# A change to a kernel

A Trainium2 kernel in raw Bass. Each change is traced through the code before it is run; then its result is given, and at the end why.

## The inputs

From the reference program:

~~~python
kernel_name = 'mk_gnn_resnorm_d4_gnn_r16_5b4d64'
~~~

The reference program's inputs, by name, type and shape:

~~~text
x: float32 [3125, 256]
src: int32 [100000]
dst: int32 [100000]
edge_attr_4: float32 [100000, 4]
edge_attr_8: float32 [100000, 8]
edge_weight: float32 [100000]
node_vec: float32 [3125]
L0_gnn_Wq: float32 [256, 256]
L0_gnn_bq: float32 [256]
L0_gnn_Wk: float32 [256, 256]
L0_gnn_bk: float32 [256]
L0_gnn_Wv: float32 [256, 256]
L0_gnn_bv: float32 [256]
L0_gnn_Wt: float32 [2, 8]
L0_gnn_bt: float32 [8]
L0_gnn_Wo: float32 [256, 256]
L0_gnn_bo: float32 [256]
L1_gnn_w1_s: float32 [64, 64]
L1_gnn_w1_v: float32 [64, 64]
L1_gnn_wsc_s: float32 [64, 64]
L1_gnn_wsc_v: float32 [64, 64]
L1_gnn_w2_s: float32 [128, 64]
L1_gnn_w2_v: float32 [128, 64]
L1_gnn_fc_w1: float32 [8, 64]
L1_gnn_fc_w2: float32 [64, 64]
L1_gnn_fc_w3: float32 [64, 256]
L1_gnn_g_s: float32 [64]
L1_gnn_g_v: float32 [64]
L2_gnn_Wq: float32 [256, 256]
L2_gnn_bq: float32 [256]
L2_gnn_Wk: float32 [256, 256]
L2_gnn_bk: float32 [256]
L2_gnn_Wv: float32 [256, 256]
L2_gnn_bv: float32 [256]
L2_gnn_Wo: float32 [256, 256]
L2_gnn_bo: float32 [256]
L3_gnn_W1: float32 [256, 256]
L3_gnn_b1: float32 [256]
L3_gnn_W2: float32 [256, 256]
L3_gnn_b2: float32 [256]
~~~

## The kernel

This version passes the check below. Parts that the changes do not touch are left out, as marked.

~~~python
from contextlib import ExitStack
import numpy as np
import concourse.bass as bass
from concourse import mybir
F32 = mybir.dt.float32
I32 = mybir.dt.int32
BF16 = mybir.dt.bfloat16
ALU = mybir.AluOpType
ACT = mybir.ActivationFunctionType
AX = mybir.AxisListType
P = 128
N_NODES = 3125
N_EDGES = 100000
D = 256
H = 8
DH = D // H
HC = DH + 1
AC = H * HC
MUL = 64
# ... lines 20 to 25 left out
Q = 4
# ... lines 27 to 34 left out
CREDIT = U
class Macro:
    def __init__(self, i, off, before=0, per=U):
        self.i, self.off, self.before, self.per = i, off, before, per
        self.u, self.v = off % per, off % 2
    def done(self, lag=0):
        return self.i * self.per + (self.off + 1 + CREDIT - lag + self.before)
# ... lines 42 to 45 left out
class Chain:
    def __init__(self, engine, sem):
        self.e, self.sem, self.n, self.i, self.per, self.at = engine, sem, 0, 0, 0, 0
    def __call__(self, ins):
        ins.then_inc(self.sem, 1)
# ... lines 51 to 55 left out
        self.i, self.per, self.at = i, per, self.n
# ... lines 57 to 60 left out
def top(ap):
    return ap.bitcast(BF16)[..., 1::2]
def bcast(ap, axis, shape):
    return ap.unsqueeze(axis).to_broadcast(shape)
def gnn_kernel(nc, io, out):
    ctx = ExitStack()
    with ctx:
        def sb(name, shape, dt=F32):
            return ctx.enter_context(nc.sbuf_tensor(name, shape, dt))
# ... lines 70 to 73 left out
        WD, WS = 3, 16
        TT = NMA * Q
        recs = {"d": dram("rec_d", [P * TT, WD]), "s": dram("rec_s", [P * TT, WS])}
# ... lines 77 to 79 left out
        x3 = dram("x3", [NB * P, D])
        iota = sb("iota", [P, P])
        iota26 = sb("iota26", [P, NB])
        pcol = sb("pcol", [P, 1])
        ident = sb("ident", [P, P])
        ones = sb("ones", [P, P])
        x_sb = sb("x_sb", [P, NB, D])
        qz = sb("qz", [P, NB, D])
        acc_raw = sb("acc", [P, NB, AC + D])
        qp = acc_raw[:, :, AC:AC + D].bitcast(BF16)
        m_run = sb("m_run", [P, NB, H])
        jmap = {"d": sb("jmap_d", [1, NMA], I32), "s": sb("jmap_s", [1, NMA], I32)}
        deg = sb("deg", [P, NB])
        rec = {"d": sb("rec_sb_d", [P, U, Q, WD + 1]), "s": sb("rec_sb_s", [P, U, Q, WS])}
# ... lines 94 to 100 stand in the diff
        wts = sb("wts", [P, 3 * 2 * D])
        rows = sb("rows", [P, 3 * D])
        by_src = sb("by_src", [P, 3, EC])
        ps = ctx.enter_context(nc.psum_tensor("ps", [P, 8, 512], F32))
        sems = {}
        credits = []
        def S(name):
            if name not in sems:
                sems[name] = sem(name)
            return sems[name]
        T = nc.tensor
        V = nc.vector
        A = nc.scalar
        G = nc.gpsimd
# ... lines 115 to 126 left out
        ai = acc_raw[:, :, :].rearrange("p a b -> p (a b)")
# ... lines 128 to 144 left out
        in_bucket = [(many[:, b * HE:(b + 1) * HE] if b < 16 else big[:, (b - 16) * HE:(b - 15) * HE]).bitcast(BF16)
# ... lines 146 to 150 left out
        fills = {"d": room[:, 0:FR * WD], "s": room[:, FR * WD:FR * (WD + WS)]}
# ... lines 152 to 155 left out
        upto = work[0:NB, 128:128 + EC]
        first = work[0:NB, 912:912 + EC]
# ... lines 158 to 168 left out
        jcmp = oh[0:1, :, :, :].rearrange("p a b c -> p (a b c)")
        def consts_vector(e):
# ... lines 171 to 173 left out
            c(V.memset(ones[:, :], 1.0))
# ... lines 175 to 180 left out
            c(V.tensor_scalar(ident[:, :], iota[:, :], pcol[:, 0:1], None, ALU.is_equal))
# ... lines 182 to 184 left out
            for n in range(3):
                c(V.tensor_scalar(weigh[32 * n:32 * n + NB, :], ident[32 * n:32 * n + NB, 32 * n:32 * n + NB],
                                  float(256 ** n), None, ALU.mult))
            c.wait()
        def consts_sync(e):
# ... lines 190 to 199 left out
            for w, k in ((WD, "d"), (WS, "s")):
# ... lines 201 to 203 left out
        def consts_gpsimd(e):
            G.iota(iota[:, :], [[1, P]], base=0, channel_multiplier=0,
                   allow_small_or_imprecise_dtypes=True).then_inc(S("s_iota"), 1)
            G.iota(iota26[:, :], [[1, NB]], base=0, channel_multiplier=0,
                   allow_small_or_imprecise_dtypes=True).then_inc(S("s_iota"), 1)
            G.iota(pcol[:, :], [[1, 1]], base=0, channel_multiplier=1,
                   allow_small_or_imprecise_dtypes=True).then_inc(S("s_iota"), 1)
            G.iota(jcmp[:, 0:NMA], [[1, NMA]], base=0, channel_multiplier=0,
                   allow_small_or_imprecise_dtypes=True).then_inc(S("s_iota"), 1)
            G.memset(room[:, 0:FR * (WD + WS)], 0.0).then_inc(S("s_fillv"), 1)
            e.wait_ge(S("s_fillv"), 1)
            for w, k in ((WD, "d"), (WS, "s")):
                G.memset(fills[k].rearrange("p (r w) -> p r w", w=w)[:, :, 1:2], -1.0).then_inc(S("s_fillv"), 1)
        phase(sync=consts_sync, vector=consts_vector, gpsimd=consts_gpsimd)
        def sort(k):
# ... lines 219 to 222 left out
            s_mask, s_cnt, s_mac, s_pre, s_part, s_at, s_took = (S(f"s_sort_{n}") for n in (
                "mask", "cnt", "mac", "pre", "part", "at", "took"))
            one, each = (1, 0) if k == "d" else (2, NB)
            halves_ = [slice(h * HE, (h + 1) * HE) for h in range(2)]
# ... lines 227 to 232 left out
            def place(e):
# ... lines 234 to 297 left out
                c(V.tensor_tensor(wide, bcast(jcmp[:, 0:NMA], 2, [1, NMA, NB]),
                                  bcast(inc, 1, [1, NMA, NB]), ALU.is_ge))
# ... lines 300 to 303 left out
            def totals(e):
# ... lines 305 to 314 left out
                for b in range(NB):
                    if b >= 2:
                        e.wait_ge(s_took, each + b - 1)
                    for h in range(2):
                        T.matmul(psP[b % 2][:, h, :], top(tri), in_bucket[b][:, halves_[h]], start=True, stop=False)
# ... lines 320 to 323 left out
        def write_by_dst():
# ... lines 325 to 328 left out
            def fill_ring(e):
                e.wait_ge(S("s_pos_d"), 1)
                def turn(i, at_i):
                    for h in range(2):
# ... lines 333 to 335 left out
                        for w, col in parts:
# ... lines 337 to 339 left out
                            A.activation(o, col[:, bass.ds(at, RH)], ACT.Copy).then_inc(S("s_ring_d"), 1)
                        A.activation(pring[:, h * RH:(h + 1) * RH], pos_i[:, bass.ds(at, RH)], ACT.Copy)\
# ... lines 342 to 360 left out
        def write_by_src():
# ... lines 362 to 364 left out
            size = [b - a for a, b in zip(begin, begin[1:])]
# ... lines 366 to 369 left out
            rr = wts[:, 0:per_round * WS].rearrange("p (t w) -> p t w", w=WS)
            pr = rows[:, 128:128 + per_round].bitcast(I32)
            def of(g):
                return slice(begin[g], begin[g + 1])
            def attrs(e, at, g):
                e.dma_start(rr[:, of(g), :], io["edge_attrs"][:, bass.ds(at, size[g]), :]).then_inc(came[g], 16)
            def fill(e, i, g):
# ... lines 377 to 379 left out
                G.tensor_copy(rr[:, of(g), 0:2].rearrange("p t w -> p w t"), by_src[:, 0:2, bass.ds(at, size[g])])
                G.tensor_copy(pr[:, of(g)], by_src[:, 2, bass.ds(at, size[g])].bitcast(I32)).then_inc(filled, 1)
# ... lines 382 to 408 left out
        def first_projection():
# ... lines 410 to 413 left out
            xt = work[:, 1024:2048].rearrange("p (v u c) -> p v u c", v=2, u=2)
            kv = big[:, 0:2048].rearrange("p (v u c) -> p v u c", v=2, u=2)
# ... lines 416 to 484 left out
        def early_loads(e):
# ... lines 486 to 490 left out
            e.dma_start(deg[:, :], io["node_vec"]).then_inc(S("s_wt"), 16)
# ... lines 492 to 526 left out
        def stages(tag, *names, credit=CREDIT):
            made = {}
            for n in names:
                made[n] = sem(f"{tag}_{n}")
                credits.append((made[n], credit))
            return made
        def row_bcast(src):
            return src.partition_broadcast(P)
        tile_sems = stages("tile", "copy", "turn", "xt", "mm", "evac")
# ... lines 536 to 540 left out
        def project(tag, n_chunks, zin, loads, groups, evac, out_dma=None, prepare=None, prep_ws=None,
# ... lines 542 to 562 left out
            def copies(e):
                e.wait_ge(s_ready, ready)
                with e.Fori(0, NB // 2) as i:
                    for u in range(2):
                        m = Macro(i, u, before, 2)
                        e.wait_ge(s["turn"], m.done(2))
                        to = xs[:, u, 0:wide]
# ... lines 570 to 600 left out
            def scalar(e):
                with e.Fori(0, NB // 2) as i:
                    for u in range(2):
# ... lines 604 to 606 left out
                        A.activation(xt[:, u, 0:wide], ps[:, u, 0:wide], ACT.Copy).then_inc(s["xt"], 1)
# ... lines 608 to 655 left out
        def layernorm(tag, before=None, after=None, roots=(), have_stats=False):
# ... lines 657 to 683 left out
            def scalar(e):
                for n, t in enumerate(todo):
                    e.wait_ge(s_act[0], base + n + 1)
                    A.activation(t, t, ACT.Sqrt).then_inc(s_act[1], 1)
# ... lines 688 to 699 left out
        def macro_loops(ahead, first, body, after=None, start=0, side=None):
# ... lines 701 to 718 left out
        def attention(L, k, table):
# ... lines 720 to 733 left out
            acc = acc_raw[:, :, 0:AC]
            r_sb = rec[k]
# ... lines 736 to 768 left out
            def record(e, m):
                at = e.snap(m.index() * Q)
                e.wait_ge(s["mq"], m.done(U))
                G.tensor_copy(r_sb[:, m.u, :, 0:WD], all_d[:, bass.ds(at, Q), :]).then_inc(s["rec"], 1)
# ... lines 773 to 822 left out
            def transposes(e, m):
                e.wait_ge(s["oh"], m.done())
# ... lines 825 to 827 left out
                last.then_inc(s["tr"], 1)
            def queries(e, m, some=range(Q), j=None):
# ... lines 830 to 833 left out
                for q in some:
                    to = psQ[m.v][:, q * D:(q + 1) * D]
# ... lines 836 to 873 left out
            def sums(e, m, some=range(Q)):
                if some[0] == 0:
                    e.wait_ge(s["p"], m.done())
                    e.wait_ge(s["pv"], m.done())
                    e.wait_ge(s["flush"], m.done(o_lag))
                for q in some:
                    last = T.matmul(psO[m.v], oh[:, m.u, q, :], pvb[:, m.v, q, :], start=(q == 0), stop=(q == Q - 1))
                if some[-1] == Q - 1:
                    last.then_inc(s["sum"], 1)
# ... lines 883 to 918 left out
            def evac(e, m):
                if timed:
                    e.wait_ge(s["rec"], m.done())
                    A.activation(r_sb[:, m.u, :, WD], r_sb[:, m.u, :, 1], ACT.Relu, scale=NEG).then_inc(s["far"], 1)
                e.wait_ge(s["tr"], m.done())
# ... lines 924 to 926 left out
                A.activation(oht[:, m.v, :], turned, ACT.Copy).then_inc(s["oht"], 1)
            def log_times(e, m):
                e.wait_ge(s["td"], m.done())
                A.activation(ln, ab, ACT.Ln, scale=1.0 / 3600.0, bias=1.0).then_inc(s["ln"], 1)
            def preload(e, m):
                e.wait_ge(s["warm"], m.done(1))
                A.activation(warm, ones[:, 0:1], ACT.Exp).then_inc(s["warm"], 1)
            def act(e, m):
                if not timed:
                    e.wait_ge(s["st"], m.done())
                    A.activation(st3[0:96, :], bank7[0:96, 192:256].bitcast(BF16), ACT.Copy).then_inc(s["sp"], 1)
                e.wait_ge(s["f"], m.done())
                e.wait_ge(s["sum"], m.done(2))
                e.wait_ge(s["flush"], m.done(2))
                A.activation(pvb[:, m.v, :, :].rearrange("p q (h c) -> p q h c", c=HC)[:, :, :, DH],
                             v4(sm), ACT.Exp)
                A.activation(psP[m.v], sm, ACT.Exp).then_inc(s["p"], 1)
                A.activation(ff[m.v], dd, ACT.Exp).then_inc(s["ef"], 1)
# ... lines 945 to 966 left out
            def one_hot(e, m, q):
                if q == 0:
                    have_record(e, m)
                    e.wait_ge(s["sum"], m.done(U))
                ins = V.tensor_scalar(oh[:, m.u, q, :], iota[:, :], r_sb[:, m.u, q, 1:2], None, ALU.is_equal)
                if q == Q - 1:
                    ins.then_inc(s["oh"], 1)
# ... lines 974 to 1102 left out
            def rescale(c, e, m, j):
                aj = acc[:, bass.ds(j, 1), :].rearrange("p a (h c) -> p (a h) c", c=HC)
                e.wait_ge(s["ef"], m.done())
                e.wait_ge(s["flush"], m.done(1))
                return c(V.tensor_tensor(aj, aj, bcast(ff[m.v], 2, [P, H, HC]), ALU.mult))
            def add_sums(c, e, m, j, k_fl):
                aj = acc[:, bass.ds(j, 1), :].rearrange("p a (h c) -> p (a h) c", c=HC)
                c.wait(k_fl)
                e.wait_ge(s["sum"], m.done())
                V.tensor_tensor(aj, aj, psO[m.v].rearrange("p (h c) -> p h c", c=HC), ALU.add).then_inc(s["flush"], 1)
# ... lines 1113 to 1140 left out
        def attention_by_node(table):
# ... lines 1142 to 1151 left out
            acc = acc_raw[:, :, 0:AC]
            r_sb = rec["s"]
# ... lines 1154 to 1182 left out
            def gather(e, m):
# ... lines 1184 to 1186 left out
                for q in range(Q):
                    e.indirect_dma_start(
                        out=gat[:, m.u, q, :], out_offset=None, in_=table,
                        in_offset=bass.IndirectOffsetOnAxis(ap=r_sb[:, m.u, q, 0:1].bitcast(I32), axis=0),
                    ).then_inc(s_gather[m.u], 16)
            def weight_values(e, m):
# ... lines 1193 to 1196 left out
                G.tensor_tensor(pw[:, :, :, 0:DH], gv, pw[:, :, :, DH:HC].to_broadcast([P, Q, H, DH]),
# ... lines 1198 to 1201 left out
            def pool(e):
                G.memset(acc, 0.0).then_inc(S("zeroed"), 1)
# ... lines 1204 to 1207 left out
            def turn_one_hots(e, m):
                e.wait_ge(s["oh"], m.done())
                e.wait_ge(s["oht"], m.done(1))
                e.wait_ge(s["sp"], m.done(2))
                for q in range(Q):
                    last = T.transpose(turned[:, q * P:(q + 1) * P], top(oh[:, m.u, q, :]), identb)
                last.then_inc(s["tr"], 1)
            def queries(e, m):
# ... lines 1216 to 1218 left out
                for q in range(Q):
                    o = top(oht[m.u][:, q * P:(q + 1) * P])
                    to = psQ[:, q * D:(q + 1) * D]
                    T.matmul(to, o, qp[:, bass.ds(j, 1), 0:D], start=True, stop=False)
                    T.matmul(to, o, qp[:, bass.ds(j, 1), D:2 * D], start=False, stop=False)
                    last = T.matmul(to, o, top(qz[:, bass.ds(j, 1), :]), start=False, stop=True)
                last.then_inc(s["qx"], 1)
            def turn_scores(e, m):
# ... lines 1227 to 1229 left out
                for q in range(Q):
                    last = T.transpose(scores[:, q * P:(q + 1) * P],
                                       top(s3[m.u][:, q].rearrange("p k h -> p (k h)")), identb)
                last.then_inc(s["st"], 1)
            def node_scores(e, m, pair):
# ... lines 1235 to 1237 left out
                to = psH[pair % 2]
                for n in range(2):
                    T.matmul(to[:, n, :], bigI, nh[m.u], start=True, stop=False)
                for n in range(2):
                    h = 2 * pair + n
                    last = T.matmul(to[:, n, :], sel[:, h:h + 1].to_broadcast([P, P]), st3[m.v],
# ... lines 1244 to 1251 left out
            def sums(e, m, some):
                if some[0] == 0:
                    e.wait_ge(s["pv"], m.done())
                    e.wait_ge(s["flush"], m.done(1))
                for q in some:
                    last = T.matmul(psO, oh[:, m.u, q, :], pvb[:, m.v, q, :], start=(q == 0), stop=(q == Q - 1))
                if some[-1] == Q - 1:
                    last.then_inc(s["sum"], 1)
            def tensor_turn(e, M, start=False):
# ... lines 1261 to 1264 left out
                if not start:
                    sums(e, z, range(Q))
# ... lines 1267 to 1285 left out
            def one_hots(e, m):
                e.wait_ge(s_rec[m.u], m.turns(16))
                for q in range(Q):
                    last = A.activation(away[:, q, :], iota[:, :], ACT.Abs, scale=-1.0, bias=r_sb[:, m.u, q, 1:2])
                last.then_inc(s["far"], 1)
                e.wait_ge(s["far"], m.done())
                e.wait_ge(s["sum"], m.done(U))
                A.activation(oh[:, m.u, :, :], away, ACT.Relu, scale=-1.0, bias=1.0).then_inc(s["oh"], 1)
            def keep_one_hots(e, m):
                e.wait_ge(s["tr"], m.done())
                A.activation(nh[m.u], turned, ACT.Identity, scale=-1.0, bias=1.0)
                A.activation(oht[m.u], turned, ACT.Copy).then_inc(s["oht"], 1)
            def keep_scores(e, m):
                e.wait_ge(s["st"], m.done())
                A.activation(st3[m.v][0:24, :], scores, ACT.Copy).then_inc(s["sp"], 1)
            def exponents(e, m):
                e.wait_ge(s["f"], m.done())
                e.wait_ge(s["sum"], m.done(2))
                A.activation(pvb[:, m.v, :, :].rearrange("p q (h c) -> p q h c", c=HC)[:, :, :, DH],
                             v4(sm), ACT.Exp).then_inc(s["p"], 1)
                A.activation(ff[m.v], dd, ACT.Exp).then_inc(s["ef"], 1)
# ... lines 1307 to 1331 left out
            def split_scores(c, e, m, k):
                t = s3[m.u]
                c.wait(k)
                k = c(V.tensor_tensor(t[:, :, 1, :], t[:, :, 0, :], top(t[:, :, 0, :]), ALU.subtract))
                c.wait(k)
                V.tensor_tensor(t[:, :, 2, :], t[:, :, 1, :], top(t[:, :, 1, :]), ALU.subtract).then_inc(s["s3"], 1)
            def by_head(j):
                return acc[:, bass.ds(j, 1), :].rearrange("p a (h c) -> p (a h) c", c=HC)
            def rescale(e, m, j):
                e.wait_ge(s["ef"], m.done())
                e.wait_ge(s["flush"], m.done(1))
                V.tensor_tensor(by_head(j), by_head(j), bcast(ff[m.v], 2, [P, H, HC]), ALU.mult)\
                    .then_inc(s["rs"], 1)
            def add_sums(e, m, j):
                e.wait_ge(s["rs"], m.done())
                e.wait_ge(s["sum"], m.done())
                V.tensor_tensor(by_head(j), by_head(j), psO.rearrange("p (h c) -> p h c", c=HC), ALU.add)\
                    .then_inc(s["flush"], 1)
# ... lines 1350 to 1377 left out
            def vector(e):
                c = vchain(e)
                c(V.memset(m_run[:, :, :], NEG))
                c(V.tensor_copy(identb, ident[:, :]))
                c(V.tensor_scalar(bigI, ident[:, :], NEG, None, ALU.mult))
                c(V.memset(wts[:, 1024:1536], 0.0))
                c(V.tensor_tensor(sel_f, ident[:, 0:8], ident[:, 8:16], ALU.add))
                c.wait()
                c(V.tensor_tensor(sel, sel_f, ident[:, 16:24], ALU.add))
# ... lines 1387 to 1395 left out
                e.wait_ge(S("zeroed"), 2)
# ... lines 1397 to 1407 left out
        def qkv(tag, L, table):
# ... lines 1409 to 1420 left out
            def split(e, m, c, _evac):
                at = bass.ds(m.index(), 1)
                for part in range(2):
                    c.wait()
                    c(V.tensor_copy(qp[:, at, part * D:(part + 1) * D], qz[:, at, :]))
                    c.wait()
                    c(V.tensor_tensor(qz[:, at, :], qz[:, at, :], qp[:, at, part * D:(part + 1) * D], ALU.subtract))
            project(tag, 2, x_sb, loads, groups, evac, store_rows(table, 2 * D), prep_ws=scaled, finish=(5, split))
        bn = big[:, 2048:2048 + 6 * NB].rearrange("p (j k) -> p j k", k=6)
# ... lines 1430 to 1437 left out
        def out_proj(tag, L, prepare=None):
# ... lines 1439 to 1441 left out
            def bias(e, c):
                c(V.tensor_tensor(x_sb[:, :, :], x_sb[:, :, :], bcast(rows[:, 0:D], 1, [P, NB, D]), ALU.add))
# ... lines 1444 to 1446 left out
        acc4 = acc_raw[:, :, 0:AC].rearrange("p j (h c) -> p j h c", c=HC)
        factors = big[:, 1024:1024 + NB * H].rearrange("p (j h) -> p j h", h=H)
        def weighted(at, to):
            return G.tensor_tensor(to.rearrange("p (a h c) -> p a h c", a=1, c=DH), acc4[:, at, :, 0:DH],
                                   bcast(factors[:, at, :], 3, [P, 1, H, DH]), ALU.mult)
        def softmax_over_edges():
            gmax = small[:, 0:H]
            F = big[:, 1024:1024 + NT * H]
            Fv = F.rearrange("p (j h) -> p j h", h=H)
            den = big[:, 1280:1280 + NT * H].rearrange("p (j h) -> p j h", h=H)
            part = small[:, 8:16]
            rz = small[:, 16:24]
            def vector(e):
# ... lines 1460 to 1462 left out
                V.tensor_tensor(Fv, m_run[:, 0:NT, :], bcast(gmax, 1, [P, NT, H]), ALU.subtract).then_inc(S("n0_f"), 1)
# ... lines 1464 to 1466 left out
                V.tensor_reduce(part, den.rearrange("p j h -> p h j"), AX.X, ALU.add).then_inc(S("n0_f"), 1)
# ... lines 1468 to 1470 left out
                c(V.tensor_tensor(Fv, Fv, bcast(rz, 1, [P, NT, H]), ALU.mult))
# ... lines 1472 to 1474 left out
            def scalar(e):
                e.wait_ge(S("n0_f"), 1)
                A.activation(F, F, ACT.Exp).then_inc(S("n0_e"), 1)
            def tensor(e):
                e.wait_ge(S("n0_f"), 2)
                T.matmul(ps[:, 7, 0:H], ones[:, :], part, start=True, stop=True).then_inc(S("n0_z"), 1)
# ... lines 1481 to 1487 left out
        y_scale = MUL ** -0.5
        def layer1():
# ... lines 1490 to 1494 left out
            for c in range(2):
                for which, (ws, wv) in enumerate((("L1_gnn_w1_s", "L1_gnn_w1_v"), ("L1_gnn_wsc_s", "L1_gnn_wsc_v"))):
                    for half in range(2):
                        w = ws if c == 0 and half == 0 else wv
                        loads.append((w_blocks(c, which)[half * MUL:(half + 1) * MUL, half * MUL:(half + 1) * MUL],
                                      io[w]))
            groups = [(c, 0, 2 * P, [(c, wy[:, c, :])]) for c in range(2)]
            def split(e, c):
                c(V.tensor_copy(qz[:, :, 0:MUL], x_sb[:, :, 0:MUL]))
                for d in range(3):
                    c(V.tensor_copy(qz[:, :, (d + 1) * MUL:(d + 2) * MUL], x_sb[:, :, MUL + d::3]))
                c.wait()
            def evac(e, m, pp, st):
                V.tensor_scalar(qz[:, bass.ds(m.index(), 1), :].rearrange("p a (c n) -> p (a c) n", c=2),
                                pp[:, :, P:2 * P], y_scale, None, ALU.mult)
                return V.tensor_scalar(st[:, 0:D].rearrange("p (c n) -> p c n", c=2), pp[:, :, 0:P],
                                       y_scale, None, ALU.mult)
            def clear(e):
                V.memset(wts[:, 0:4 * P], 0.0).then_inc(w_zero, 1)
# ... lines 1514 to 1520 stand in the diff
            cB = sem("e1_cB")
            r_sb = rec["s"]
            fc1 = [rows[0:Q * WS, t * P:(t + 1) * P] for t in range(2)]
            fc2 = rows[:, 256:384]
            fc3 = rows[:, 384:640]
# ... lines 1526 to 1542 stand in the diff
                r = recs["s"].rearrange("(p m q) w -> m p (q w)", p=P, q=Q)
                e.dma_start(r_sb[:, m.u, :, :].rearrange("p q w -> p (q w)"),
                            r[bass.ds(i, 1)].rearrange("a p c -> p (a c)")).then_inc(s_rec[m.u], 16)
            def sync(e):
                e.wait_ge(S("e1_go"), 1)
                for q in range(Q):
                    half, t = q // 2 * MUL, q % 2
                    e.dma_start(fc1[t][WS * q + 6:WS * q + 14, half:half + MUL], io["L1_gnn_fc_w1"]).then_inc(S("e1_fc"), 16)
                for half in (0, MUL):
                    e.dma_start(fc2[half:half + MUL, half:half + MUL], io["L1_gnn_fc_w2"]).then_inc(S("e1_fc"), 16)
                    e.dma_start(fc3[half:half + MUL, :], io["L1_gnn_fc_w3"]).then_inc(S("e1_fc"), 16)
                macro_loops(3, sync_a, lambda e, M: sync_a(e, M(3)))(e)
            def pool_a(e, m):
                e.wait_ge(s_rec[m.u], m.turns(16))
                e.wait_ge(s["msg"], m.done(U))
                e.sem_inc(S("s_gp"), 1)
                for q in range(Q):
                    e.indirect_dma_start(
                        out=rows_y[m.u][:, q, :], out_offset=None, in_=y1,
                        in_offset=bass.IndirectOffsetOnAxis(ap=r_sb[:, m.u, q, 0:1].bitcast(I32), axis=0),
# ... lines 1563 to 1589 stand in the diff
            def sums(e, m, q):
                if q == 0:
# ... lines 1592 to 1601 stand in the diff
                e.wait_ge(S("e1_fc"), 16 * (Q + 4))
                e.wait_ge(S("e1_go"), 1)
                for m in range(2):
                    for part in (transposes, layer_1, layer_2, layer_3):
                        part(e, Macro(0, m))
# ... lines 1607 to 1633 stand in the diff
                    e.wait_ge(s_rec[m.u], m.turns(16))
                    e.wait_ge(s["sum"], m.done(U))
                ins = V.tensor_scalar(oh[:, m.u, q, :], iota[:, :], r_sb[:, m.u, q, 1:2], None, ALU.is_equal)
                if q == Q - 1:
                    ins.then_inc(s["oh"], 1)
            def messages(c, e, m, nxt):
                y = rows_y[m.u]
                yv = y[:, :, MUL:4 * MUL].rearrange("p q (d n) -> p q d n", d=3)
                shd = r_sb[:, m.u, :, 3:6]
                shb = bcast(shd, 3, [P, Q, 3, MUL])
                o = msg[m.v]
                e.wait_ge(s_gather[m.u], m.turns(64) + gathered[m.u])
                k = c(V.tensor_tensor(g3, yv, shb, ALU.mult))
                one_hot(e, nxt, 0)
                one_hot(e, nxt, 1)
                c.wait(k)
                k = c(V.tensor_tensor(dot, g3[:, :, 0, :], g3[:, :, 1, :], ALU.add))
                one_hot(e, nxt, 2)
                c.wait(k)
                k_dot = c(V.tensor_tensor(dot, dot, g3[:, :, 2, :], ALU.add))
# ... lines 1654 to 1665 stand in the diff
            def add_sums(c, e, m):
# ... lines 1667 to 1678 stand in the diff
                for m in range(2):
                    for q in range(Q):
                        one_hot(e, Macro(0, m), q)
                cc = Chain(e, cB)
                messages(cc, e, Macro(0, 0), Macro(0, 2))
                per = cc.n
                e.wait_ge(S("zeroed"), 1)
                def turn(e, M):
                    c = Chain(e, cB)
                    c.n = per * M(1).off
                    c.enter(M(1).i, U * per)
                    messages(c, e, M(1), M(3))
                    assert c.n - c.at == per
# ... lines 1692 to 1698 stand in the diff
                  scalar=macro_loops(2, act, lambda e, M: act(e, M(2))), tensor=tensor, vector=dve)
            w2 = wts[:, 0:P].rearrange("p (k n) -> p k n", k=2)
            s_act = (sem("o1_go"), sem("o1_root"))
            dn = small[:, 0:NB]
            def by_degree(at, to):
                return G.tensor_tensor(to.rearrange("p (a n) -> p a n", a=1), acc[:, at, :],
# ... lines 1705 to 1711 stand in the diff
                c(V.reciprocal(dn, deg[:, :]))
                c.wait()
            def root(e):
                e.wait_ge(s_act[0], 1)
                A.activation(deg[:, :], deg[:, :], ACT.Sqrt).then_inc(s_act[1], 1)
            phase(vector=scale, scalar=root)
            out_scale = (2 * MUL) ** -0.5 * MUL ** -0.5
            def w_adjust(e, c):
                c(V.tensor_scalar(w2[MUL:P, 0, :], w2[MUL:P, 0, :], INV_SQRT3, None, ALU.mult))
            squares = small[:, 128:128 + 2 * NB]
            def sum_squares(e, m, c, evac):
                e.wait_ge(evac, m.done())
                for n, (a, b) in enumerate(((0, MUL), (MUL, D))):
                    z = of_block(qz, m)[:, a:b]
# ... lines 1726 to 1730 left out
            project("o1", 4, acc, [(w2[:, 0, :], io["L1_gnn_w2_s"]), (w2[:, 1, :], io["L1_gnn_w2_v"]),
                                   (rows[:, 0:MUL], row_bcast(io["L1_gnn_g_s"])),
                                   (rows[:, MUL:2 * MUL], row_bcast(io["L1_gnn_g_v"]))],
                    [(0, c * MUL, (c + 1) * MUL, [(c, w2[:, min(c, 1), :])]) for c in range(4)], evac2,
                    prep_ws=w_adjust, stage_in=by_degree, finish=(2, sum_squares), spread=True)
            def rms(e, c, s_act, n_root):
# ... lines 1737 to 1739 left out
                rstd(e, c, s_act, n_root, st_, 1.0 / MUL, tmp_)
                for j in range(NB):
                    zs, zv = qz[:, j, 0:MUL], qz[:, j, MUL:D].rearrange("p (d n) -> p d n", d=3)
                    c(V.scalar_tensor_tensor(zs, zs, st_[:, j:j + 1], rows[:, 0:MUL], ALU.mult, ALU.mult))
                    c(V.scalar_tensor_tensor(zv, zv, st_[:, NB + j:NB + j + 1],
                                             bcast(rows[:, MUL:2 * MUL], 1, [P, 3, MUL]), ALU.mult, ALU.mult))
                c.wait()
                zs = qz[:, :, 0:MUL]
                xs_ = x_sb[:, :, 0:MUL]
                c(V.tensor_tensor(xs_, xs_, zs, ALU.add))
                for d in range(3):
                    xd = x_sb[:, :, MUL + d::3]
                    c(V.tensor_tensor(xd, xd, qz[:, :, (d + 1) * MUL:(d + 2) * MUL], ALU.add))
# ... lines 1753 to 1768 left out
        def layer3():
            s = stages("e3", "rec", "oh", "sum", "flush")
            gathered = gathers(U, NM + 3)
            every_gather = list(rounds_gathered)
            r_sb = rec["d"]
            acc = acc_raw[:, :, 0:D]
            def record(e, m):
                at = e.snap(m.index() * Q)
                e.wait_ge(s["sum"], m.done(U))
                A.activation(r_sb[:, m.u, :, 0:WD], all_d[:, bass.ds(at, Q), :], ACT.Copy).then_inc(s["rec"], 1)
# ... lines 1779 to 1781 left out
            def pool_a(e, m):
                e.wait_ge(s["rec"], m.done())
                e.wait_ge(s["sum"], m.done(U))
                e.sem_inc(S("s_gp"), 1)
                for q in range(Q):
                    e.indirect_dma_start(
                        out=gat[:, m.u, q, 0:D], out_offset=None, in_=x3,
                        in_offset=bass.IndirectOffsetOnAxis(ap=r_sb[:, m.u, q, 0:1].bitcast(I32), axis=0),
# ... lines 1790 to 1794 left out
            def pe(e, m):
                e.wait_ge(s["oh"], m.done())
                e.wait_ge(s_gather[m.u], m.turns(64) + gathered[m.u])
                e.wait_ge(s["flush"], m.done(2))
                for q in range(Q):
                    last = T.matmul(ps[:, 5 + m.v, 0:D], oh[:, m.u, q, :], gat[:, m.u, q, 0:D],
                                    start=(q == 0), stop=(q == Q - 1))
                last.then_inc(s["sum"], 1)
            def tensor(e):
                macro_loops(0, None, lambda e, M: pe(e, M(0)))(e)
            def dve_a(e, m):
                e.wait_ge(s["rec"], m.done())
                e.wait_ge(s["sum"], m.done(U))
                for q in range(Q):
                    last = V.tensor_scalar(oh[:, m.u, q, :], iota[:, :], r_sb[:, m.u, q, 1:2],
                                           r_sb[:, m.u, q, 2:3], ALU.is_equal, ALU.mult)
                last.then_inc(s["oh"], 1)
            def dve_b(e, m):
                j = e.value_load(jmap["d"][0:1, bass.ds(m.index(), 1)], min_val=0, max_val=NB - 1)
                e.wait_ge(s["flush"], m.done(1))
                e.wait_ge(s["sum"], m.done())
                aj = acc[:, bass.ds(j, 1), :]
                V.tensor_tensor(aj, aj, ps[:, 5 + m.v, 0:D], ALU.add).then_inc(s["flush"], 1)
            def dve(e):
                V.memset(acc, 0.0).then_inc(S("e3_z"), 1)
# ... lines 1820 to 1823 left out
            wide = acc_raw[:, :, 0:2 * D]
# ... lines 1825 to 1837 left out
            def both_inputs(at, to):
                G.tensor_copy(to[:, 0:D], wide[:, at, 0:D])
                return G.tensor_copy(to[:, D:2 * D], x_sb[:, at, :])
# ... lines 1841 to 1901 left out
def layout(inputs):
# ... lines 1903 to 1908 left out
    ins = {
# ... lines 1910 to 1917 left out
    for name, a in inputs.items():
        if name[:2] in ("L0", "L1", "L2", "L3"):
            ins[name] = np.asarray(a)
    for name in ("L3_gnn_W1", "L3_gnn_W2"):
        ins[name] = np.ascontiguousarray(ins[name].T)
    return {k: np.ascontiguousarray(a) for k, a in ins.items()}
# ... lines 1924 to 1933 left out
~~~

## The check

Each version is built for the chip and then run in the instruction-level simulator with its race detector on. The run must end, and the outputs must be finite and agree with the reference within bounds. A version can fail by a data race, a semaphore race, a deadlock, NaN or inf, wrong values, a read of memory that it has not written, or a refusal by the build. The simulator fills memory that was never written with NaN and refuses most reads of bytes that still belong to an earlier tile. The race detector takes semaphore waits and drains, with what follows from them, as order. Queue order serves between TensorE's matmuls and transposes, except in the row-tile case below; on another engine it does not order a compute instruction's write after an earlier compute instruction's read, whatever the distance. It also counts as data races, when nothing orders them, two engines on one PSUM bank and 32-partition quadrant, reads included; two matmuls from different row tiles of one tiling mode into one bank and quadrant; and two Pool instructions in which different Q7 cores both read or both write the same 16 partitions, the cores being counted from each operand's start partition. A wait on an engine's compute instruction covers its earlier compute instructions. Most reads of SBUF or PSUM bytes last written under another tensor's name are refused, padding included.

## Change 1, to the kernel above

~~~diff
--- before.py
+++ after.py
@@ -94,7 +94,7 @@
         all_d = sb("all_d", [P, TT, WD])
         gat = sb("gat", [P, U, Q, 2 * D])
         oh = sb("oh", [P, U, Q, P])
-        big = sb("big", [P, 4 * Q * D])
+        big = sb("big", [P, 4 * Q * D + 2 * Q])
         work = sb("work", [P, 2432])
         tri = work[:, 0:P]
         small = sb("small", [P, 640])
@@ -1514,7 +1514,7 @@
                 e.wait_ge(w_zero, 1)
             phase(vector=clear)
             project("p1", 2, qz, loads, groups, evac, store_rows(y1, D), prepare=split)
-            s = stages("e1", "oh", "tr", "at", "h1", "g1", "h2", "g2", "w", "wac", "wr", "msg", "sum", "flush")
+            s = stages("e1", "oh", "tr", "at", "h1", "g1", "h2", "g2", "w", "wac", "msg", "sum", "flush")
             s_rec = [sem(f"e1_rec{u}") for u in range(U)]
             gathered = gathers(U, NM + 3)
             every_gather = list(rounds_gathered)
@@ -1526,17 +1526,21 @@
             at = work[0:Q * WS, 0:P]
             h1 = work[:, 128:384]
             h2 = work[:, 384:640]
-            wac = work[:, 1536:2048].rearrange("p (q a n) -> p q a n", q=Q, a=2)
-            wb = work[:, 2048:2304].rearrange("p (q n) -> p q n", q=Q)
             spare = gat[:, 1, 2:4, :].rearrange("p a b -> p (a b)")
             g3 = spare[:, 0:768].rearrange("p (q d n) -> p q d n", q=Q, d=3)
             dot = spare[:, 768:1024].rearrange("p (q n) -> p q n", q=Q)
             rows_y = [gat[:, u, 0:2, :].rearrange("p a (b c) -> p (a b) c", c=D) for u in range(U)]
-            msg = [big[:, u * 2048:(u + 1) * 2048].rearrange("p (q c h n) -> p q c h n", q=Q, c=4, h=2)
-                   for u in range(2)]
-            psW = ps[:, 3:5, :].rearrange("p b c -> p (b c)").rearrange("p (q k n) -> p q k n", q=Q, k=4)
-            psDeg = [ps[:, 2, 0:1], ps[:, 7, 0:1]]
+            MW = 2 * D + 1
+            rows_m = [big[:, u * Q * MW:(u + 1) * Q * MW].rearrange("p (q w) -> p q w", q=Q) for u in range(2)]
+            msg = [t[:, :, 0:2 * D].rearrange("p q (c h n) -> p q c h n", c=4, h=2) for t in rows_m]
+            psW = [ps[:, b:b + 2, :].rearrange("p b c -> p (b c)").rearrange("p (q k n) -> p q k n", q=Q, k=4)
+                   for b in (3, 6)]
+            ps_at = ps[0:Q * WS, 0, 384:384 + P]
+            ps_h1, ps_h2 = ps[:, 1, 0:2 * P], ps[:, 1, 2 * P:4 * P]
+            parts_m = (slice(0, D), slice(D, MW))
+            psM = [[ps[:, 2, 0:D], ps[:, 5, 0:MW - D]], [ps[:, 2, D:2 * D], ps[:, 0, 0:MW - D]]]
             acc = acc_raw[:, :, 0:2 * D]
+            acc_m = acc_raw[:, :, 0:MW]
             def sync_a(e, m):
                 i = e.snap(m.index())
                 e.wait_ge(s["msg"], m.done(U))
@@ -1563,27 +1567,27 @@
                     ).then_inc(s_gather[m.u], 16)
             def transposes(e, m):
                 e.wait_ge(s_rec[m.u], m.turns(16))
-                e.wait_ge(s["g2"], m.done(1))
+                e.wait_ge(s["at"], m.done(1))
                 e.sem_inc(S("s_pe"), 1)
-                T.transpose(ps[0:Q * WS, 0, 0:P], r_sb[:, m.u, :, :].rearrange("p q w -> p (q w)"), ident[:, :])                    .then_inc(s["tr"], 1)
+                T.transpose(ps_at, r_sb[:, m.u, :, :].rearrange("p q w -> p (q w)"), ident[:, :])                    .then_inc(s["tr"], 1)
             def layer_1(e, m):
                 e.wait_ge(s["at"], m.done())
                 e.wait_ge(s["g1"], m.done(1))
                 for t in range(2):
-                    last = T.matmul(ps[:, 1, t * P:(t + 1) * P], fc1[t], at, start=True, stop=True)
+                    last = T.matmul(ps_h1[:, t * P:(t + 1) * P], fc1[t], at, start=True, stop=True)
                 last.then_inc(s["h1"], 1)
             def layer_2(e, m):
                 e.wait_ge(s["g1"], m.done())
                 e.wait_ge(s["g2"], m.done(1))
                 e.sem_inc(S("s_pe"), 1)
-                T.matmul(ps[:, 0, 0:2 * P], fc2, h1, start=True, stop=True).then_inc(s["h2"], 1)
+                T.matmul(ps_h2, fc2, h1, start=True, stop=True).then_inc(s["h2"], 1)
             def layer_3(e, m):
                 e.wait_ge(s["g2"], m.done())
-                e.wait_ge(s["wr"], m.done(1))
+                e.wait_ge(s["msg"], m.done(2))
                 for t in range(2):
                     for half in (0, MUL):
                         q = half // MUL * 2 + t
-                        last = T.matmul(psW[:, q].rearrange("p k n -> p (k n)"),
+                        last = T.matmul(psW[m.v][:, q].rearrange("p k n -> p (k n)"),
                                         h2[half:half + MUL, t * P:(t + 1) * P], fc3[half:half + MUL, :],
                                         start=True, stop=True)
                 last.then_inc(s["w"], 1)
@@ -1592,10 +1596,8 @@
                     e.wait_ge(s["oh"], m.done())
                     e.wait_ge(s["msg"], m.done())
                     e.wait_ge(s["flush"], m.done(2))
-                T.matmul(psDeg[m.v], top(oh[:, m.u, q, :]), top(ones[:, 0:1]), start=(q == 0), stop=(q == Q - 1))
-                ins = T.matmul(ps[:, 5 + m.v, :], oh[:, m.u, q, :],
-                               msg[m.v][:, q].rearrange("p c h n -> p (c h n)"),
-                               start=(q == 0), stop=(q == Q - 1))
+                for part, to in zip(parts_m, psM[m.v]):
+                    ins = T.matmul(to, oh[:, m.u, q, :], rows_m[m.v][:, q, part], start=(q == 0), stop=(q == Q - 1))
                 if q == Q - 1:
                     ins.then_inc(s["sum"], 1)
             def tensor(e):
@@ -1607,27 +1609,27 @@
                 def turn(e, M):
                     transposes(e, M(2))
                     sums(e, M(0), 0)
+                    sums(e, M(0), 1)
                     layer_1(e, M(2))
-                    sums(e, M(0), 1)
+                    sums(e, M(0), 2)
                     layer_2(e, M(2))
-                    sums(e, M(0), 2)
                     sums(e, M(0), 3)
                     layer_3(e, M(2))
                 macro_loops(0, None, turn)(e)
             def act(e, m):
                 e.wait_ge(s["tr"], m.done())
                 e.wait_ge(s["h1"], m.done(1))
-                A.activation(at, ps[0:Q * WS, 0, 0:P], ACT.Copy).then_inc(s["at"], 1)
+                A.activation(at, ps_at, ACT.Copy).then_inc(s["at"], 1)
                 e.wait_ge(s["h1"], m.done())
                 e.wait_ge(s["h2"], m.done(1))
-                A.activation(h1, ps[:, 1, 0:2 * P], ACT.Silu, scale=8.0 ** -0.5).then_inc(s["g1"], 1)
+                A.activation(h1, ps_h1, ACT.Silu, scale=8.0 ** -0.5).then_inc(s["g1"], 1)
                 e.wait_ge(s["h2"], m.done())
                 e.wait_ge(s["w"], m.done(1))
-                A.activation(h2, ps[:, 0, 0:2 * P], ACT.Silu, scale=MUL ** -0.5).then_inc(s["g2"], 1)
+                A.activation(h2, ps_h2, ACT.Silu, scale=MUL ** -0.5).then_inc(s["g2"], 1)
                 e.wait_ge(s["w"], m.done())
-                e.wait_ge(s["wr"], m.done(1))
                 for q in range(Q):
-                    last = A.activation(wac[:, q], psW[:, q, 0:3:2, :], ACT.Copy, scale=r_sb[:, m.u, q, 2:3])
+                    w = psW[m.v][:, q, 0:3:2, :]
+                    last = A.activation(w, w, ACT.Copy, scale=r_sb[:, m.u, q, 2:3])
                 last.then_inc(s["wac"], 1)
             def one_hot(e, m, q):
                 if q == 0:
@@ -1654,12 +1656,12 @@
                 one_hot(e, nxt, 3)
                 e.wait_ge(s["sum"], m.done(2))
                 e.wait_ge(s["wac"], m.done())
-                k_wb = c(V.tensor_tensor(wb, psW[:, :, 1, :], y[:, :, 0:MUL], ALU.mult))
+                wa, wb, wc, wd = (psW[m.v][:, :, k, :] for k in range(4))
+                k_wb = c(V.tensor_tensor(wb, wb, y[:, :, 0:MUL], ALU.mult))
                 c.wait(k_dot)
-                V.tensor_tensor(o[:, :, 0, 1, :], psW[:, :, 3, :], dot, ALU.mult)
-                V.tensor_tensor(o[:, :, 0, 0, :], wac[:, :, 0, :], y[:, :, 0:MUL], ALU.mult)
-                V.tensor_tensor(o[:, :, 1:4, 1, :], bcast(wac[:, :, 1, :], 2, [P, Q, 3, MUL]), yv, ALU.mult)\
-                    .then_inc(s["wr"], 1)
+                V.tensor_tensor(o[:, :, 0, 1, :], wd, dot, ALU.mult)
+                V.tensor_tensor(o[:, :, 0, 0, :], wa, y[:, :, 0:MUL], ALU.mult)
+                V.tensor_tensor(o[:, :, 1:4, 1, :], bcast(wc, 2, [P, Q, 3, MUL]), yv, ALU.mult)
                 c.wait(k_wb)
                 V.tensor_tensor(o[:, :, 1:4, 0, :], bcast(wb, 2, [P, Q, 3, MUL]), shb, ALU.mult)\
                     .then_inc(s["msg"], 1)
@@ -1667,12 +1669,14 @@
                 j = e.value_load(jmap["s"][0:1, bass.ds(m.index(), 1)], min_val=0, max_val=NB - 1)
                 e.wait_ge(s["flush"], m.done(1))
                 e.wait_ge(s["sum"], m.done())
-                dj, aj = deg[:, bass.ds(j, 1)], acc[:, bass.ds(j, 1), :]
-                V.tensor_tensor(dj, dj, psDeg[m.v], ALU.add)
-                V.tensor_tensor(aj, aj, ps[:, 5 + m.v, :], ALU.add).then_inc(s["flush"], 1)
+                for part, of in zip(parts_m, psM[m.v]):
+                    aj = acc_m[:, bass.ds(j, 1), part]
+                    last = V.tensor_tensor(aj, aj, of, ALU.add)
+                last.then_inc(s["flush"], 1)
             def dve(e):
                 c = vchain(e)
-                c(V.memset(deg[:, :], 0.0))
+                for t in rows_m:
+                    c(V.memset(t[:, :, 2 * D:MW], 1.0))
                 c(V.memset(rows[:, 0:384], 0.0))
                 c.wait()
                 e.sem_inc(S("e1_go"), 1)
@@ -1692,7 +1696,7 @@
                     add_sums(c, e, M(0))
                 macro_loops(0, None, turn)(e)
             def pool(e):
-                G.memset(acc, 0.0).then_inc(S("zeroed"), 1)
+                G.memset(acc_m, 0.0).then_inc(S("zeroed"), 1)
                 macro_loops(3, pool_a, lambda e, M: pool_a(e, M(3)))(e)
                 all_landed(e, every_gather)
             phase(sync=sync, gpsimd=pool,
@@ -1705,7 +1709,7 @@
                                        bcast(dn[:, at], 2, [P, 1, 2 * D]), ALU.mult)
             def scale(e):
                 c = vchain(e)
-                c(V.tensor_scalar(deg[:, :], deg[:, :], 1.0, None, ALU.max))
+                c(V.tensor_scalar(deg[:, :], acc_m[:, :, 2 * D], 1.0, None, ALU.max))
                 c.wait()
                 e.sem_inc(s_act[0], 1)
                 e.wait_ge(s_act[1], 1)
~~~

### Trace

1. The hunks in order.
 - `big` grows by 2 * Q = 8 floats, 32 bytes a partition.
 - Semaphore `wr` leaves the `e1` stages.
 - `wac` and `wb` in `work` go. `rows_m` is 2 × 4 × 513 floats in `big`; `psW` becomes banks 3-4 and 6-7; `ps_at` is bank 0 cols 384:512; h1 and h2 share bank 1; `psM` takes banks 2 and 5 for v = 0, banks 2 and 0 for v = 1; `acc_m` is 513 columns of `acc_raw`.
 - `transposes` waits `at` instead of `g2`; `layer_3` waits `msg.done(2)` instead of `wr`.
 - `sums` drops the degree matmul and does two matmuls per q into `psM`.
 - The order in `turn` changes; `act` scales `psW` in place.
 - `messages` multiplies from PSUM, with `wb` in place.
 - `add_sums` adds two parts; memsets of ones replace the `deg` memset; `pool` clears `acc_m`; `scale` takes the degree from column 512.

2. Sizes. `MW` = 513 and Q * MW = 2052, so two buffers need 4104 floats; `big` is 4 * 4 * 256 + 8 = 4104. An exact fit. `acc_raw` rows hold AC + D = 264 + 256 = 520, so 513 fit. The parts are 256 and 257 floats, each within one bank. A growth of 32 bytes a partition is small and likely still fits; the sum over all tensors is not taken here.

3. Is column 512 written before it is read? `for t in rows_m: c(V.memset(t[:, :, 2 * D:MW], 1.0))` runs before `c.wait()` and before the first `messages`, and `messages` writes only `0:2 * D`. Each `sums` waits `msg`, a later Vector instruction, so the ones are covered. Every edge row adds 1 through the one-hot, so column 512 is the degree. `G.memset(acc_m, 0.0)` zeroes it, and Vector waits `zeroed`. That use is sound.

4. Are the new operands legal? `V.tensor_tensor(wb, wb, y..., ALU.mult)` has one PSUM input and one SBUF input and writes fp32 to PSUM. `wd`, `wa` and `wc` each pair with an SBUF operand. The ACT copy in place on `psW` is fp32. The Trainium skill's PSUM page allows Vector and Scalar fp32 writes there and one PSUM tensor input per Vector instruction. Nothing is refused here.

5. Meaning of `done`: `off + 1 + CREDIT - lag` on a credited semaphore, so `done()` for trip m covers completions 0..m, `done(1)` covers 0..m-1 and `done(2)` covers 0..m-2.

6. Banks 3-4 and 6-7. Could `layer_3(m)` overwrite a `psW` still being read? `e.wait_ge(s["msg"], m.done(2))` covers messages(m-2), the last user of that half, and messages waited `wac`, so ACT's accesses are behind it too. Row tiles: half 0 gives q = 0, 1 in the first bank, half 64 gives q = 2, 3 in the second, so no two row tiles share a bank. Trip 2: layer_3(2) follows sums(0), which already waited msg(0). Closed.

7. Bank 1, h1 and h2. May PE write h1(m+1) while ACT reads h2(m)? `layer_1` waits `at` of m+1. On ACT that copy comes after the h2 read of `act(m)`, and a wait on an instruction covers its earlier ones. `layer_2(m)` waits g1(m), so the h1 read is over. Closed, and each matmul is start and stop in one, so shared `has_written` bits do no harm.

8. Bank 0. It holds `ps_at` on partitions 0-63 and, for odd trips, `psM[1][1]` on all 128. Take the turn with M(0) = 1. PE issues `transposes(3)` into `ps_at`, which increments `tr`. ACT then runs `A.activation(at, ps_at, ACT.Copy)` after waiting `tr` of 3. PE's next is `sums(1, 0)`, whose waits are:
 `e.wait_ge(s["oh"], m.done())`, `e.wait_ge(s["msg"], m.done())`, `e.wait_ge(s["flush"], m.done(2))`.
 These cover oh(1), msg(1) and flush(-1), the last being credit. Does any follow at(3)? messages(1) waits wac(1), which ACT issues before at(3). oh(1) is earlier, in the prologue. None implies at(3). The first PE wait on at(3) is in `layer_1(3)`, now after `sums(1, 0)` and `sums(1, 1)`. So PE writes bank 0, quadrants 0 and 1, with nothing ordering it against ACT's read of the same bank and quadrants. The columns differ (0:257 against 384:512), but the bank rule goes by bank and quadrant: the PSUM page of the Trainium skill says disjoint columns still collide.

9. Was this guarded before? `psDeg` and the sums lay in banks 2, 7, 5 and 6, and bank 0 held only the transpose and h2, ordered by `g2.done(1)`. The new placement brings a new user into bank 0 without a wait.

10. Bank 2 holds `psM[0][0]` and `psM[1][0]`. Vector's order is messages(m+1), then `add_sums(m)`, which waits sum(m) and reads bank 2. PE's `sums(m+1, 0)` waits msg(m+1), issued before add_sums(m), and `flush.done(2)`, which reaches only flush(m-1). Between them PE passes `layer_3(m+2)` (msg(m), g2(m+2)) and `transposes(m+3)` (records, at(m+2)); none implies flush(m). For m = 0: add_sums(0) reads bank 2 cols 0:256 while sums(1) may write cols 256:512. The two halves alternate safely for their own bytes, but the bank is shared by PE and Vector in all quadrants. Previously banks 5 and 6 kept neighbouring trips apart.

11. Also for odd m, `add_sums(m)` reads bank 0 while `transposes(m+3)` writes `ps_at` after only `at` of m+2. That is a third unordered pair.

12. Could a deadlock come first? transposes(m) waits at(m-1); at(m) waits tr(m) and h1(m-1); layer_2(m) waits g1(m) and g2(m-1); g2(m) waits h2(m) and w(m-1); layer_3(m) waits msg(m-2), whose sums PE has already passed. Every wait points to earlier work. No cycle appears.

13. Values: accumulation groups of consecutive trips in bank 2 are issued whole, one after the other, and in bank 0 the transpose precedes the sums' start within a turn, so clearing bits loses no partial sum by itself. The chain count in `messages` is still four calls.

14. Weighing: space, legality, first writes and waits on `psW` close. Steps 8 and 10 leave unordered two-engine accesses to banks 0 and 2 that recur through the loop, and the race detector counts these whatever the columns. The forecast is a PSUM bank conflict, reported as a data race.

Verdict before the run: it fails with a data race (chance of passing: 4 in 100).

### Result

The version failed with a data race.

~~~text
PsumBankConflict: PSUM bank conflict (core 0): DVE READ(ps) and the earlier PE WRITE(ps) both use PSUM bank 2, partitions 0-31, and nothing orders them: the earlier instruction is PE instruction #4289 and engine DVE is only synchronized with PE instructions through #4281.
Prior Instruction I-6872 :  PE Matmult out=[dt.float32@ps_set+1280:[[4096, 128], [1, 256]]] in=[dt.float32@big_set+2565:[[4104, 128], [1, 256]], dt.float32@oh_set+640:[[2048, 128], [1, 128]]] start_tensor_calc=False stop_tensor_calc=False tile_size=(128, 128) tile_position=(0, 0) 
Current Instruction I-3956 : DVE TensorTensor out=[dt.float32@acc_set:R[DVE_tmp_3961][[13520, 128], [1, 256]]] in=[dt.float32@acc_set:R[DVE_tmp_3961][[13520, 128], [1, 256]], dt.float32@ps_set+1024:[[4096, 128], [1, 256]]] op=AluOpType.add 
~~~

## Trying a fix

Step 10 found it: PE #4289 writes `psM[1][0]` at 1280, DVE reads `psM[0][0]` at 1024, both bank 2; DVE is ordered only through #4281. `sums` must wait for the preceding flush. Steps 8 and 11 need bank 0 left to `ps_at`; bank 5 can serve both parities.

~~~diff
--- before.py
+++ after.py
@@ -1539,5 +1539,5 @@
             ps_h1, ps_h2 = ps[:, 1, 0:2 * P], ps[:, 1, 2 * P:4 * P]
             parts_m = (slice(0, D), slice(D, MW))
-            psM = [[ps[:, 2, 0:D], ps[:, 5, 0:MW - D]], [ps[:, 2, D:2 * D], ps[:, 0, 0:MW - D]]]
+            psM = [[ps[:, 2, 0:D], ps[:, 5, 0:MW - D]], [ps[:, 2, D:2 * D], ps[:, 5, 0:MW - D]]]
             acc = acc_raw[:, :, 0:2 * D]
             acc_m = acc_raw[:, :, 0:MW]
@@ -1596,5 +1596,5 @@
                     e.wait_ge(s["oh"], m.done())
                     e.wait_ge(s["msg"], m.done())
-                    e.wait_ge(s["flush"], m.done(2))
+                    e.wait_ge(s["flush"], m.done(1))
                 for part, to in zip(parts_m, psM[m.v]):
                     ins = T.matmul(to, oh[:, m.u, q, :], rows_m[m.v][:, q, part], start=(q == 0), stop=(q == Q - 1))
~~~

`sums(m)` now follows `add_sums(m-1)`, so banks 2 and 5 alternate between PE and Vector. Bank 0 holds only `ps_at`, ordered by `tr` and `at`. The new wait closes no cycle: `add_sums(m-1)` needs sum(m-1) and sits behind `messages(m)`, whose weights PE issued two turns earlier. The first trip has its credit. The remaining risk is a second fault the first hid, in left-out loop code or in the values. Chance of passing: 88 in 100.

The patched version passed the check.

The pass confirms that the two edits together leave no conflict that the check reports, in banks 0, 2 or 5; neither edit was run alone, and the patched version was not run on a chip. The patch cures the fault. It gives up the overlap of `add_sums(m)` with `sums(m+1)`, so the alternating columns of bank 2 no longer buy anything. The rest of the change stays, and the printed code shows no further place to mend.

## Why change 1 failed

The deciding rule is that bank and quadrant count, not columns. The check states it, and so does the Trainium skill's PSUM page, which measured TensorE writes with Vector reads at disjoint columns raising `PSUM_COLLISION`, with wrong reads. Before the change, neighbouring trips summed into banks 5 and 6, so a wait for the flush two trips back was enough. A chip would be harmed whenever the two accesses overlap in time; not run here.

The trace in hindsight. Step 10 decided it: the right pair, bank 2, and `flush.done(2)` stopping at flush(m-1). The message bears out the pair, the bank and the missing order; the wait itself is read from the code.

No run tests the bank 0 pairs of steps 8 and 11 in isolation. By the printed code they are real: `transposes` waits only for its records and for `at` of the trip before, and the first two `sums` calls of a turn come before `layer_1`, the first wait for the newest `at`. The patched version has neither pair, since its `psM` leaves bank 0.

The closings of steps 2, 3, 4, 6 and 7 concern lines that the patched version keeps; its pass supports them in the simulator.

To carry over. When a change packs the accumulators of alternating trips into one PSUM bank on the same 32-partition quadrants, recheck every wait with a lag of two: the other engine's read of the previous trip must finish before the next trip's first matmul there, whatever columns each uses.
